# Two-layer cross-attention network with S4D convolution, top-2 experts and LoRA experts

A Trainium2 kernel in Tile, and a series of changes to it. Each change is traced through the code, then its result is given.

The kernel passes 4096 tokens, held in SBUF as eight groups `X[g]`, through two layers. In the first, `pipelined` interleaves Python generators: `attn0` does top-32 attention and writes modulated inputs into `XC[0]` (groups 0 to 3) or `XC[1]` (groups 4 to 7), `s4d_kernel` uses `XC[1]` as scratch while it builds the Toeplitz matrices `BT`, `conv` multiplies by `BT` in place, and `post0` adds the feed-forward block. Later phases scatter rows to experts through DRAM, gather and weight the results, run a second attention and finish with gated LoRA experts. TensorE fills eight PSUM banks shared by three tags, and VectorE and ScalarE empty them while GpSimd works on SBUF. Waits follow from the order in which the code issues accesses to each tile, and the tiles of one tag share `bufs` slots.

## The kernel

This version passes the check below.

~~~python
import math
from contextlib import ExitStack
import numpy as np
import concourse.bass as bass
import concourse.tile as tile
from concourse import mybir
from concourse._compat import with_exitstack
from concourse.masks import make_identity
F32 = mybir.dt.float32
I32 = mybir.dt.int32
U32 = mybir.dt.uint32
U8 = mybir.dt.uint8
AF = mybir.ActivationFunctionType
ALU = mybir.AluOpType
AX = mybir.AxisListType
PSUM = bass.MemoryType.PSUM
DRAM = bass.MemoryType.DRAM
P = 128
NT = 32
NG = 8
GT = 4
EPS = 1e-5
TAKEN = -3.0e38
MASKED = -1.0e30
E8 = 8
CAP = 512
NSLOT = E8 * CAP
PV = {}
_at = 0
for _n, _w in (
    ("log_dt", 1), ("D_skip", 1), ("g_ffn", 1), ("b_ffn", 1), ("b1", 4), ("rb1", 4),
    ("bq", 1), ("bk", 1), ("bv", 1), ("eb1", 32), ("lb1", 16), ("lb3", 16),
    ("A_re", 64), ("A_im", 64), ("C_re", 64), ("C_im", 64),
):
    PV[_n] = (_at, _w)
    _at += _w
NPV = _at
RV = {}
_at = 0
for _n, _w in (
    ("g_in", 128), ("b_in", 128), ("g_out", 128), ("b_out", 128), ("b2", 128), ("bo", 128),
    ("eb2", 1024), ("bf_in", 256), ("bf_out", 256), ("rb2", 8), ("mod_gate", 1), ("scale", 1),
):
    RV[_n] = (_at, _w)
    _at += _w
NRV = _at
def bc(ap, axis, n):
    a = ap.unsqueeze(axis)
    shape = list(a.shape)
    shape[axis] = n
    return a.to_broadcast(shape)
def pipelined(stages, beside=()):
    todo, live, beside = list(stages), [], list(beside)
    end = object()
    while todo or live:
        if todo:
            live.append(todo.pop(0))
        live = [s for s in live if next(s, end) is not end]
        beside = [s for s in beside if next(s, end) is not end]
    for s in beside:
        for _ in s:
            pass
@with_exitstack
def fused_kernel(ctx: ExitStack, tc: tile.TileContext, d, out):
    nc = tc.nc
    V, A, G, T = nc.vector, nc.scalar, nc.gpsimd, nc.tensor
    cst = ctx.enter_context(tc.tile_pool(name="cst", bufs=1))
    wk = ctx.enter_context(tc.tile_pool(name="wk", bufs=2))
    sm = ctx.enter_context(tc.tile_pool(name="sm", bufs=3))
    pst = ctx.enter_context(tc.tile_pool(name="pst", bufs=2, space=PSUM))
    psm = ctx.enter_context(tc.tile_pool(name="psm", bufs=4, space=PSUM))
    pss = ctx.enter_context(tc.tile_pool(name="pss", bufs=2, space=PSUM))
    dram = ctx.enter_context(tc.tile_pool(name="dram", bufs=1, space=DRAM))
    def pt():
        return pst.tile([P, 512], F32, tag="t", name="pt")
    def pm():
        return psm.tile([P, 512], F32, tag="m", name="pm")
    def ps():
        return pss.tile([P, 512], F32, tag="s", name="ps")
    def w4(tag, **kw):
        return wk.tile([P, GT, P], F32, tag=tag, name=tag, **kw)
    x_v = d["x"].rearrange("(n p) c -> p n c", p=P)
    ctx_v = d["ctx"].rearrange("(n p) c -> p n c", p=P)
    out_v = out.rearrange("(n p) c -> p n c", p=P)
    X = []
    for g in range(NG):
        X.append(cst.tile([P, GT, P], F32, tag=f"X{g}", name=f"X{g}"))
    ctxT = [cst.tile([96, 512], F32, tag=f"ctxT{g}", name=f"ctxT{g}") for g in range(NG)]
    nc.sync.dma_start(X[0], x_v[:, 0:GT, :])
    pv = cst.tile([P, NPV], F32, name="pv")
    nc.sync.dma_start(pv, d["pv"])
    rv = cst.tile([P, NRV], F32, name="rv")
    nc.scalar.dma_start(rv, d["rv"].to_broadcast([P, NRV]))
    def col(name, i=0):
        a, _ = PV[name]
        return pv[:, a + i : a + i + 1]
    def cols(name):
        a, w = PV[name]
        return pv[:, a : a + w]
    def row(name):
        a, w = RV[name]
        return rv[:, a : a + w]
    def load(name, shape, src, eng=nc.sync):
        t = cst.tile(shape, F32, tag=name, name=name)
        eng.dma_start(t, src)
        return t
    Wq0 = load("Wq0", [P, P], d["Wq0"])
    Wk0 = load("Wk0", [96, P], d["Wk0"])
    Wv0 = load("Wv0", [96, P], d["Wv0"])
    WF = load("WF", [P, 512], d["WF"])
    vm8 = cst.tile([P, NT, 64], U8, name="vm8")
    for b2 in range(2):
        nc.scalar.dma_start(
            vm8[64 * b2 : 64 * b2 + 64],
            bc(d["vmask"].rearrange("(n two) g -> two n g", two=2)[b2], 0, 64),
        )
    tm8 = cst.tile([P, NT], U8, name="tm8")
    nc.scalar.dma_start(tm8, d["tmask"])
    W1 = load("W1", [P, 512], d["W1"])
    W2 = load("W2", [P, 4, P], d["W2"].rearrange("(c p) e -> p c e", p=P))
    rw1 = load("rw1", [P, 512], d["rw1"])
    rw2 = load("rw2", [P, 4, E8], d["rw2"].rearrange("p (c e) -> p c e", e=E8))
    Wq1 = load("Wq1", [P, P], d["Wq1"])
    Wk1 = load("Wk1", [96, P], d["Wk1"])
    Wv1 = load("Wv1", [96, P], d["Wv1"])
    Wo1 = load("Wo1", [P, P], d["Wo1"])
    WgT = load("WgT", [P, E8], d["WgT"])
    lb2 = load("lb2", [E8, P], d["lb2"])
    ident = cst.tile([P, P], F32, name="ident")
    make_identity(nc, ident)
    ones = cst.tile([P, P], F32, name="ones")
    G.memset(ones, 1.0)
    mhalf = cst.tile([P, GT], F32, name="mhalf")
    G.memset(mhalf, -0.5)
    tri = cst.tile([P, P], F32, name="tri")
    G.affine_select(
        out=tri, in_=ones, compare_op=ALU.is_gt, fill=0.0, base=0, pattern=[[1, P]], channel_multiplier=-1
    )
    I2 = cst.tile([P, 64], F32, name="I2")
    V.tensor_tensor(I2, ident[:, 0:64], ident[:, 64:128], ALU.add)
    def block_mask(name, width, n):
        m = cst.tile([P, n], F32, tag=name, name=name)
        G.affine_select(
            out=m, in_=ones[:, 0:n], compare_op=ALU.is_ge, fill=0.0, base=0,
            pattern=[[-width, n]], channel_multiplier=1,
        )
        G.affine_select(
            out=m, in_=m, compare_op=ALU.is_ge, fill=0.0, base=width - 1,
            pattern=[[width, n]], channel_multiplier=-1,
        )
        return m
    m32 = block_mask("m32", 32, 4)
    m64 = block_mask("m64", 64, 2)
    m8 = block_mask("m8", 8, 16)
    mh = cst.tile([P, 4], F32, name="mh")
    V.tensor_reduce(mh, m8.rearrange("p (r h) -> p h r", h=4), AX.X, ALU.add)
    iota8 = cst.tile([P, E8], F32, name="iota8")
    G.iota(iota8, pattern=[[1, E8]], base=0, channel_multiplier=0, allow_small_or_imprecise_dtypes=True)
    tm4 = cst.tile([P, NT], F32, name="tm4")
    V.tensor_copy(tm4, tm8)
    V.tensor_scalar(tm4, tm4, 0.25, None, ALU.mult)
    mg = row("mod_gate")
    V.tensor_scalar(WF, WF, mg, None, ALU.mult)
    fb = cst.tile([P, 512], F32, name="fb")
    V.tensor_scalar(fb[:, 0:256], row("bf_in"), mg, None, ALU.mult)
    V.tensor_scalar(fb[:, 256:512], row("bf_out"), mg, None, ALU.mult)
    V.tensor_scalar(fb[:, 0:128], fb[:, 0:128], 1.0, None, ALU.add)
    V.tensor_scalar(fb[:, 256:384], fb[:, 256:384], 1.0, None, ALU.add)
    disp = dram.tile([NSLOT, P], F32, name="disp")
    eo_d = dram.tile([NSLOT, P], F32, name="eo_d")
    zero = cst.tile([P, 512], F32, name="zero")
    G.memset(zero, 0.0)
    nc.sync.dma_start(
        disp.rearrange("(p a b) c -> p a (b c)", p=P, b=4), bc(zero, 1, NSLOT // P // 4)
    )
    def ln_stats(src, keep=None):
        st = sm.tile([P, GT, 6], F32, tag="st", name="st")
        for j in range(GT):
            V.bn_stats(st[:, j, :], src[:, j, :])
        mv = keep if keep is not None else sm.tile([P, GT, 2], F32, tag="mv", name="mv")
        for j in range(GT):
            V.bn_aggr(mv[:, j, :], st[:, j, :])
        ve = sm.tile([P, GT], F32, tag="ve", name="ve")
        G.tensor_scalar(ve, mv[:, :, 1], EPS, None, ALU.add)
        G.tensor_tensor(mv[:, :, 1], ve, mhalf, ALU.pow)
        return mv
    def ln_apply(dst, src, mv):
        for j in range(GT):
            V.tensor_scalar(dst[:, j, :], src[:, j, :], mv[:, j, 0:1], mv[:, j, 1:2], ALU.subtract, ALU.mult)
    def to_features(src):
        t = pt()
        for j in range(GT):
            T.transpose(t[:, j * P : (j + 1) * P], src[:, j, :], ident)
        return t
    l0 = ExitStack()
    big = l0.enter_context(tc.tile_pool(name="big", bufs=1))
    stat = [big.tile([P, GT, 2], F32, tag=f"stat{g}", name=f"stat{g}") for g in range(NG)]
    cT = [big.tile([P, 512], F32, tag=f"cT{g}", name=f"cT{g}") for g in range(NG)]
    XC = [big.tile([P, P, 16], F32, tag=f"XC{h}", name=f"XC{h}") for h in range(2)]
    BT = big.tile([P, P, 64], F32, name="BT")
    def s4d_kernel():
        bt, x1 = BT.rearrange("p d l -> p (d l)"), XC[1].rearrange("p d n -> p (d n)")
        place = {}
        def s(tag, n=64, parts=P):
            at = place.setdefault(tag, sum(-(-w // 64) * 64 for w in width.values()))
            width[tag] = n
            assert at + n <= 2048
            return x1[0:parts, at : at + n]
        width = {}
        def tt(o, a, b, op, eng=G):
            eng.tensor_tensor(o, a, b, op)
            return o
        Are, Aim, Cre, Cim = (cols(n) for n in ("A_re", "A_im", "C_re", "C_im"))
        ebase = s("ebase")
        G.memset(ebase, math.e)
        fix = 1.0 - math.log(float(np.float32(math.e)))
        def exp_to(o, x, n):
            t = s("exc", n)
            G.tensor_tensor(o, ebase[:, 0:n], x, ALU.pow)
            G.tensor_scalar(t, x, fix, 1.0, ALU.mult, ALU.add)
            G.tensor_tensor(o, o, t, ALU.mult)
        dt = s("dt", 1)
        exp_to(dt, col("log_dt"), 1)
        are, th = s("are"), s("th")
        V.tensor_scalar(are, Are, dt, None, ALU.mult)
        V.tensor_scalar(th, Aim, dt, None, ALU.mult)
        er = s("er")
        exp_to(er, are, 64)
        k = s("k")
        V.tensor_scalar(k, th, 1.0 / (2 * math.pi), 12582912.0, ALU.mult, ALU.add)
        V.tensor_scalar(k, k, -12582912.0, None, ALU.add)
        c1 = 6.28125
        c2 = 0.00193500518798828125
        c3 = 2 * math.pi - c1 - c2
        for c in (c1, c2, c3):
            V.scalar_tensor_tensor(th, k, -c, th, ALU.mult, ALU.add)
        V.tensor_scalar(th, th, math.pi, -math.pi, ALU.min, ALU.max)
        sn, sh = s("sn"), s("sh")
        A.activation(sn, th, AF.Sin)
        A.activation(sh, th, AF.Sin, scale=0.5)
        cs = s("cs")
        tt(cs, sh, sh, ALU.mult)
        V.tensor_scalar(cs, cs, -2.0, 1.0, ALU.mult, ALU.add)
        zr, zi = s("zr0"), s("zi0")
        tt(zr, er, cs, ALU.mult)
        tt(zi, er, sn, ALU.mult)
        z1 = s("z1")
        V.tensor_scalar(z1, zr, -1.0, None, ALU.add)
        ta, tb = s("ta"), s("tb")
        nr, ni = s("nr"), s("ni")
        tt(ta, Cre, z1, ALU.mult)
        tt(tb, Cim, zi, ALU.mult)
        tt(nr, ta, tb, ALU.subtract)
        ta, tb = s("ta"), s("tb")
        tt(ta, Cre, zi, ALU.mult)
        tt(tb, Cim, z1, ALU.mult)
        tt(ni, ta, tb, ALU.add)
        q = s("q")
        ta, tb = s("ta"), s("tb")
        tt(ta, Are, Are, ALU.mult)
        tt(tb, Aim, Aim, ALU.mult)
        tt(q, ta, tb, ALU.add)
        V.reciprocal(q, q)
        V.tensor_scalar(q, q, 2.0, None, ALU.mult)
        yield
        Wr = bt[:, 0:4096].rearrange("p (l n) -> p l n", n=64)
        Wi = bt[:, 4096:6144].rearrange("p (l n) -> p l n", n=64)
        ta, tb = s("ta"), s("tb")
        tt(ta, nr, Are, ALU.mult)
        tt(tb, ni, Aim, ALU.mult)
        tt(ta, ta, tb, ALU.add)
        tt(Wr[:, 0, :], ta, q, ALU.mult)
        ta, tb = s("ta"), s("tb")
        tt(ta, ni, Are, ALU.mult)
        tt(tb, nr, Aim, ALU.mult)
        tt(ta, ta, tb, ALU.subtract)
        tt(Wi[:, 0, :], ta, q, ALU.mult)
        t1 = bt[:, 6144:8192].rearrange("p (l n) -> p l n", n=64)
        L = 1
        while L < 64:
            yield
            zrb, zib = bc(zr, 1, L), bc(zi, 1, L)
            tt(t1[:, 0:L], Wi[:, 0:L], zib, ALU.mult)
            tt(Wr[:, L : 2 * L], Wr[:, 0:L], zrb, ALU.mult)
            if L == 32:
                yield
            tt(Wr[:, L : 2 * L], Wr[:, L : 2 * L], t1[:, 0:L], ALU.subtract)
            if L < 32:
                tt(t1[:, 0:L], Wr[:, 0:L], zib, ALU.mult)
                tt(Wi[:, L : 2 * L], Wi[:, 0:L], zrb, ALU.mult)
                tt(Wi[:, L : 2 * L], Wi[:, L : 2 * L], t1[:, 0:L], ALU.add)
                ta, tb = s("ta"), s("tb")
                zr2, zi2 = s(f"zr{L.bit_length() % 2}"), s(f"zi{L.bit_length() % 2}")
                tt(ta, zr, zr, ALU.mult)
                tt(tb, zi, zi, ALU.mult)
                tt(zr2, ta, tb, ALU.subtract)
                tt(zi2, zr, zi, ALU.mult)
                tt(zi2, zi2, zi2, ALU.add)
                zr, zi = zr2, zi2
            L *= 2
        yield
        kp = s("kp")
        V.tensor_reduce(kp, Wr, AX.X, ALU.add)
        V.tensor_tensor(kp[:, 0:1], kp[:, 0:1], col("D_skip"), ALU.add)
        t = pt()
        T.transpose(t[0:64, 0:P], kp, ident)
        kT = s("kT", P, 64)
        V.tensor_copy(kT, t[0:64, 0:P])
        flip = s("flip", 127, 64)
        G.memset(flip, 0.0)
        G.affine_select(
            out=flip, in_=flip, compare_op=ALU.not_equal, fill=1.0, base=-63,
            pattern=[[1, 127]], channel_multiplier=1,
        )
        for l0_ in range(0, 64, 4):
            if l0_ % 16 == 0:
                yield
            t = pm()
            for i in range(4):
                l = l0_ + i
                for b2 in range(2):
                    T.matmul(
                        t[64 * b2 : 64 * b2 + 64, i * P : (i + 1) * P], flip[:, 63 - l : 127 - l], kT,
                        start=True, stop=True,
                    )
            A.copy(BT[:, :, l0_ : l0_ + 4].rearrange("p d l -> p l d"), t.rearrange("p (l d) -> p l d", l=4))
    wa = l0.enter_context(tc.tile_pool(name="wa", bufs=2))
    SC0 = 1.0 / float(np.sqrt(32).astype(np.float32))
    def attn0(g, pp, sh):
        if pp == 0:
            if g > 0:
                nc.sync.dma_start(X[g], x_v[:, GT * g : GT * g + GT, :])
            cx = wa.tile([P, GT, 96], F32, tag="cx", name="cx")
            nc.sync.dma_start(cx, ctx_v[:, GT * g : GT * g + GT, :])
            mv = ln_stats(X[g], stat[g])
            sh["xt"] = xt = w4("xt")
            ln_apply(xt, X[g], mv)
            t = pt()
            for j in range(GT):
                T.transpose(t[0:96, j * P : (j + 1) * P], cx[:, j, :], ident)
            A.copy(ctxT[g], t[0:96, :])
            t = to_features(xt)
            xT = wk.tile([P, 512], F32, tag="xT", name="xT")
            A.copy(xT, t)
            k = pm()
            T.matmul(k, Wk0, ctxT[g], start=True, stop=True)
            sh["Kz"] = Kz = wa.tile([P, 8, 4, 64], F32, tag="big", name="Kz")
            kv = k.rearrange("p (b k) -> p b k", k=64)
            for h in range(4):
                A.activation(Kz[:, :, h, :], kv, AF.Copy, scale=m32[:, h : h + 1])
            q = pm()
            T.matmul(q, Wq0, xT, start=True, stop=True)
            sh["qT"] = qT = wa.tile([P, 512], F32, tag="qT", name="qT")
            A.copy(qT, q)
            sh["mb"] = mb = wa.tile([P, GT, 64], F32, tag="mb", name="mb")
            V.tensor_scalar(mb, vm8[:, GT * g : GT * g + GT, :], -1.0, -MASKED, ALU.add, ALU.mult)
        yield
        s_ps = ps()
        for jj in range(2):
            j = 2 * pp + jj
            for b2 in range(2):
                T.matmul(
                    s_ps[64 * b2 : 64 * b2 + 64, jj * 256 : (jj + 1) * 256],
                    sh["qT"][:, j * P + 64 * b2 : j * P + 64 * b2 + 64], sh["Kz"][:, 2 * j + b2, :, :],
                    start=True, stop=True,
                )
        yield
        s = wa.tile([P, 8, 64], F32, tag="s", name="s")
        V.tensor_tensor(
            s.rearrange("p (j h) g -> p j h g", h=4), s_ps.rearrange("p (j h g) -> p j h g", j=2, h=4),
            bc(sh["mb"][:, 2 * pp : 2 * pp + 2, :], 2, 4), ALU.add,
        )
        mx = wa.tile([P, 8, 4, 8], F32, tag="mx", name="mx")
        rep = wa.tile([P, 8, 64], F32, tag="rep", name="rep")
        e = wa.tile([P, 8, 64], F32, tag="e", name="e")
        for n in range(4):
            for r in range(8):
                cur = s if n == 0 else rep
                V.max(mx[:, r, n, :], cur[:, r, :])
                V.match_replace(rep[:, r, :], mx[:, r, n, :], cur[:, r, :], TAKEN)
            if n == 0:
                V.tensor_tensor(e, s, mx[:, :, 0, 0:1].to_broadcast([P, 8, 64]), ALU.subtract)
                A.activation(e, e, AF.Exp, scale=SC0)
        V.scalar_tensor_tensor(e, rep, TAKEN, e, ALU.is_equal, ALU.mult)
        den = sm.tile([P, 8], F32, tag="den", name="den")
        V.tensor_reduce(den, e, AX.X, ALU.add)
        V.reciprocal(den, den)
        V.tensor_tensor(
            den.rearrange("p (j h) -> p j h", h=4), den.rearrange("p (j h) -> p j h", h=4),
            bc(tm4[:, GT * g + 2 * pp : GT * g + 2 * pp + 2], 2, 4), ALU.mult,
        )
        V.tensor_tensor(e, e, bc(den, 2, 64), ALU.mult)
        am = wa.tile([P, 2, 64], F32, tag="am", name="am")
        V.tensor_reduce(am, e.rearrange("p (j h) g -> p j g h", h=4), AX.X, ALU.add)
        am2 = wa.tile([P, 2, 2, 64], F32, tag="am2", name="am2")
        for b2 in range(2):
            A.activation(am2[:, :, b2, :], am, AF.Copy, scale=m64[:, b2 : b2 + 1])
        if pp == 0:
            mv = ln_stats(sh["xt"])
            sh["xl"] = xl = w4("xl")
            ln_apply(xl, sh["xt"], mv)
            G.tensor_tensor(xl, xl, bc(row("g_in"), 1, GT), ALU.mult)
            G.tensor_tensor(xl, xl, bc(row("b_in"), 1, GT), ALU.add)
        yield
        t = pt()
        for jj in range(2):
            T.transpose(t[:, jj * P : (jj + 1) * P], am2[:, jj, :, :].rearrange("p a g -> p (a g)"), ident)
        if pp == 0:
            sh["amT"] = wa.tile([P, 512], F32, tag="amT", name="amT")
        amT = sh["amT"]
        A.copy(amT[:, 256 * pp : 256 * pp + 256], t[:, 0:256])
        if pp == 0:
            return
        v = pm()
        for j in range(GT):
            T.matmul(v[:, j * P : (j + 1) * P], ctxT[g][:, j * P : (j + 1) * P], Wv0, start=True, stop=True)
        Vg = wa.tile([P, GT, P], F32, tag="Vg", name="Vg")
        A.copy(Vg.rearrange("p j c -> p (j c)"), v)
        c = pm()
        for j in range(GT):
            T.matmul(c[:, j * P : (j + 1) * P], Vg[:, j, :], amT[:, j * P : (j + 1) * P], start=True, stop=True)
        A.copy(cT[g], c)
        yield
        for p2 in range(2):
            f = film(g, p2, 0)
            xp = sh["xl"][:, 2 * p2 : 2 * p2 + 2, :]
            V.tensor_tensor(xp, xp, f[:, :, 0:128], ALU.mult)
            n = (GT * g + 2 * p2) % 16
            V.tensor_tensor(
                XC[g // 4][:, :, n : n + 2].rearrange("p d n -> p n d"), xp, f[:, :, 128:256], ALU.add
            )
    def film(g, pp, which):
        f_ps = pm()
        for jj in range(2):
            j = 2 * pp + jj
            T.matmul(
                f_ps[:, jj * 256 : (jj + 1) * 256], cT[g][:, j * P : (j + 1) * P],
                WF[:, 256 * which : 256 * which + 256], start=True, stop=True,
            )
        f = wa.tile([P, 2, 256], F32, tag="f", name="f")
        V.tensor_tensor(
            f, f_ps.rearrange("p (j c) -> p j c", j=2), bc(fb[:, 256 * which : 256 * which + 256], 1, 2), ALU.add
        )
        return f
    def conv(h):
        for d0 in range(0, P, 32):
            for b2 in range(2):
                r = slice(64 * b2, 64 * b2 + 64)
                y = pm()
                for dd in range(32):
                    T.matmul(
                        y[r, dd * 16 : (dd + 1) * 16], BT[r, d0 + dd, :], XC[h][r, d0 + dd, :],
                        start=True, stop=True,
                    )
                A.copy(XC[h][r, d0 : d0 + 32, :].rearrange("p d n -> p (d n)"), y[r, :])
                yield
    def post0(g):
        xt = w4("xt")
        ln_apply(xt, X[g], stat[g])
        xs = w4("xl")
        n0 = (GT * g) % 16
        for pp in range(2):
            f = film(g, pp, 1)
            yv = XC[g // 4][:, :, n0 + 2 * pp : n0 + 2 * pp + 2].rearrange("p d n -> p n d")
            xp = xs[:, 2 * pp : 2 * pp + 2, :]
            V.tensor_tensor(xp, yv, f[:, :, 0:128], ALU.mult)
            V.tensor_tensor(xp, xp, f[:, :, 128:256], ALU.add)
        G.tensor_tensor(xs, xt, xs, ALU.add)
        xtb = w4("xtb", bufs=3)
        G.tensor_tensor(xtb, xs, bc(row("b2"), 1, GT), ALU.add)
        mv = ln_stats(xs)
        yield
        hn = w4("hn")
        ln_apply(hn, xs, mv)
        t = to_features(hn)
        hT = wk.tile([P, 512], F32, tag="xT", name="hT")
        V.tensor_scalar(hT, t, col("g_ffn"), col("b_ffn"), ALU.mult, ALU.add)
        gl = wa.tile([P, 4, 512], F32, tag="big", name="gl")
        for c in range(4):
            h_ps = pm()
            T.matmul(h_ps, W1[:, c * P : (c + 1) * P], hT, start=True, stop=True)
            A.activation(gl[:, c, :], h_ps, AF.Gelu, bias=col("b1", c))
        yield
        o = pm()
        for j in range(GT):
            for c in range(4):
                T.matmul(
                    o[:, j * P : (j + 1) * P], gl[:, c, j * P : (j + 1) * P], W2[:, c, :],
                    start=(c == 0), stop=(c == 3),
                )
        yield
        V.tensor_tensor(xtb, o.rearrange("p (j c) -> p j c", j=GT), xtb, ALU.add)
        mv = ln_stats(xtb)
        on = w4("hn")
        ln_apply(on, xtb, mv)
        G.tensor_tensor(on, on, bc(row("g_out"), 1, GT), ALU.mult)
        G.tensor_tensor(on, on, bc(row("b_out"), 1, GT), ALU.add)
        G.tensor_tensor(X[g], X[g], on, ALU.add)
    def first_layer():
        s4d, conv0 = s4d_kernel(), conv(0)
        def halves():
            yield from s4d
        sh = [{} for _ in range(NG)]
        pipelined([attn0(g, pp, sh[g]) for g in range(4) for pp in range(2)], [s4d])
        pipelined([attn0(g, pp, sh[g]) for g in range(4, NG) for pp in range(2)], [conv0])
        pipelined([post0(g) for g in range(4)], [conv(1)])
        pipelined([post0(g) for g in range(4, NG)])
    first_layer()
    l0.close()
    if UPTO < 2:
        for g in range(NG):
            nc.sync.dma_start(out_v[:, GT * g : GT * g + GT, :], X[g])
        return
    l1 = ExitStack()
    ew = l1.enter_context(tc.tile_pool(name="ew", bufs=1))
    we = l1.enter_context(tc.tile_pool(name="we", bufs=2))
    ew1 = ew.tile([P, E8, 512], F32, name="ew1")
    ew2 = ew.tile([P, E8, 4, P], F32, name="ew2")
    for e in range(E8):
        nc.sync.dma_start(ew1[:, e, :], d["ew1"][e])
        nc.sync.dma_start(ew2[:, e, :, :], d["ew2"][e].rearrange("(c p) k -> p c k", p=P))
    ldif = ew.tile([P, NT], F32, name="ldif")
    kept = ew.tile([P, 2, NT], F32, name="kept")
    gidx = ew.tile([P, 2, NT], I32, name="gidx")
    sidx = ew.tile([P, 2, NT], I32, name="sidx")
    cum = ew.tile([P, NT + 1, E8], F32, name="cum")
    V.memset(cum[:, 0, :], 0.0)
    def route(g):
        n0, n1 = GT * g, GT * g + GT
        mv = ln_stats(X[g])
        xn = we.tile([P, GT, P], F32, tag="xn", name="xn", bufs=3)
        ln_apply(xn, X[g], mv)
        t = to_features(xn)
        xT = wk.tile([P, 512], F32, tag="xT", name="xT")
        A.copy(xT, t)
        hr = we.tile([P, 4, 512], F32, tag="h", name="hr")
        for c in range(4):
            h_ps = pm()
            T.matmul(h_ps, rw1[:, c * P : (c + 1) * P], xT, start=True, stop=True)
            A.activation(hr[:, c, :], h_ps, AF.Relu, bias=col("rb1", c))
        l_ps = ps()
        for j in range(GT):
            for c in range(4):
                T.matmul(
                    l_ps[:, j * E8 : (j + 1) * E8], hr[:, c, j * P : (j + 1) * P], rw2[:, c, :],
                    start=(c == 0), stop=(c == 3),
                )
        lg = sm.tile([P, GT, E8], F32, tag="lg", name="lg")
        V.tensor_tensor(
            lg, l_ps[:, 0 : GT * E8].rearrange("p (j e) -> p j e", e=E8), bc(row("rb2"), 1, GT), ALU.add
        )
        mx, oh, ef = top2(lg)
        V.tensor_tensor(ldif[:, n0:n1], mx[:, :, 1], mx[:, :, 0], ALU.subtract)
        sel = sm.tile([P, GT, E8], F32, tag="sel", name="sel")
        V.tensor_tensor(sel, oh[:, 0], oh[:, 1], ALU.add)
        for j in range(GT):
            V.tensor_tensor(cum[:, n0 + j + 1, :], cum[:, n0 + j, :], sel[:, j, :], ALU.add)
        p_ps = ps()
        T.matmul(p_ps[:, 0 : GT * E8], tri, sel.rearrange("p j e -> p (j e)"), start=True, stop=False)
        T.matmul(
            p_ps[:, 0 : GT * E8], ones, cum[:, n0:n1, :].rearrange("p j e -> p (j e)"), start=False, stop=True
        )
        po = sm.tile([P, 2, GT, E8], F32, tag="po", name="po")
        V.tensor_tensor(
            po, oh, bc(p_ps[:, 0 : GT * E8].rearrange("p (j e) -> p j e", e=E8), 1, 2), ALU.mult
        )
        pos = sm.tile([P, 2, GT], F32, tag="pos", name="pos")
        V.tensor_reduce(pos, po, AX.X, ALU.add)
        V.tensor_scalar(kept[:, :, n0:n1], pos, float(CAP), None, ALU.is_lt)
        pc = sm.tile([P, 2, GT], F32, tag="pc", name="pc")
        V.tensor_scalar(pc, pos, CAP - 1.0, None, ALU.min)
        V.scalar_tensor_tensor(pc, ef, float(CAP), pc, ALU.mult, ALU.add)
        V.tensor_copy(gidx[:, :, n0:n1], pc)
        V.tensor_scalar(pos, pos, float(CAP), 65536.0, ALU.is_ge, ALU.mult)
        V.tensor_tensor(pos, pos, pc, ALU.add)
        V.tensor_copy(sidx[:, :, n0:n1], pos)
        for j in range(GT):
            for k in range(2):
                scatter(xn[:, j, :], sidx[:, k, n0 + j : n0 + j + 1])
    def top2(lg):
        mx = sm.tile([P, GT, 8], F32, tag="mx8", name="mx8")
        ix = sm.tile([P, GT, 8], U32, tag="ix8", name="ix8")
        for j in range(GT):
            V.max(mx[:, j, :], lg[:, j, :])
            V.max_index(ix[:, j, :], mx[:, j, :], lg[:, j, :])
        ef = sm.tile([P, 2, GT], F32, tag="ef", name="ef")
        V.tensor_copy(ef, ix[:, :, 0:2].rearrange("p j k -> p k j"))
        oh = sm.tile([P, 2, GT, E8], F32, tag="oh", name="oh")
        for k in range(2):
            V.tensor_tensor(oh[:, k], bc(iota8, 1, GT), bc(ef[:, k, :], 2, E8), ALU.is_equal)
        return mx, oh, ef
    scattered = []
    def scatter(rows, idx):
        q = G.indirect_dma_start(
            out=disp[:, :], out_offset=bass.IndirectOffsetOnAxis(ap=idx, axis=0),
            in_=rows, in_offset=None, bounds_check=NSLOT - 1, oob_is_err=False,
        )
        for o in scattered:
            tc.declare_no_dep(q.ins, o.ins, reason="every slot is written by one token at most")
        scattered.append(q)
    def expert(e):
        dx = we.tile([P, 4, P], F32, tag="dx", name="dx")
        nc.sync.dma_start(dx, disp[e * CAP : (e + 1) * CAP, :].rearrange("(s p) c -> p s c", p=P))
        t = to_features(dx)
        dT = wk.tile([P, 512], F32, tag="xT", name="dT")
        V.tensor_copy(dT, t)
        h = we.tile([P, 4, 512], F32, tag="h", name="h")
        for c in range(4):
            h_ps = pm()
            T.matmul(h_ps, ew1[:, e, c * P : (c + 1) * P], dT, start=True, stop=True)
            if c % 2:
                V.tensor_scalar(h[:, c, :], h_ps, col("eb1", 4 * e + c), 0.0, ALU.add, ALU.max)
            else:
                A.activation(h[:, c, :], h_ps, AF.Relu, bias=col("eb1", 4 * e + c))
        o = pm()
        for j in range(4):
            for c in range(4):
                T.matmul(
                    o[:, j * P : (j + 1) * P], h[:, c, j * P : (j + 1) * P], ew2[:, e, c, :],
                    start=(c == 0), stop=(c == 3),
                )
        eo = we.tile([P, 4, P], F32, tag="eo", name="eo")
        V.tensor_tensor(
            eo, o.rearrange("p (j c) -> p j c", j=4), bc(row("eb2")[:, e * P : (e + 1) * P], 1, 4), ALU.add
        )
        nc.sync.dma_start(eo_d[e * CAP : (e + 1) * CAP, :].rearrange("(s p) c -> p s c", p=P), eo)
    def pair_weights(dif, n, pool):
        w = pool.tile([P, 2, n], F32, tag="pw", name="pw")
        A.activation(w[:, 1, :], dif, AF.Exp)
        V.tensor_scalar(w[:, 0, :], w[:, 1, :], 1.0, None, ALU.add)
        V.reciprocal(w[:, 0, :], w[:, 0, :])
        V.tensor_tensor(w[:, 1, :], w[:, 1, :], w[:, 0, :], ALU.mult)
        return w
    def combine(g, w):
        for j in range(GT):
            n = GT * g + j
            for k in range(2):
                ga = we.tile([P, P], F32, tag="ga", name="ga", bufs=8)
                G.indirect_dma_start(
                    out=ga, out_offset=None, in_=eo_d[:, :],
                    in_offset=bass.IndirectOffsetOnAxis(ap=gidx[:, k, n : n + 1], axis=0),
                    bounds_check=NSLOT - 1, oob_is_err=False,
                )
                V.scalar_tensor_tensor(X[g][:, j, :], ga, w[:, k, n : n + 1], X[g][:, j, :], ALU.mult, ALU.add)
    for g in range(NG):
        route(g)
    for e in range(E8):
        expert(e)
    w = pair_weights(ldif, NT, ew)
    V.tensor_tensor(w, w, kept, ALU.mult)
    for g in range(NG):
        combine(g, w)
    l1.close()
    if UPTO < 3:
        for g in range(NG):
            nc.sync.dma_start(out_v[:, GT * g : GT * g + GT, :], X[g])
        return
    lw = ctx.enter_context(tc.tile_pool(name="lw", bufs=1))
    W1e = lw.tile([P, E8, 256], F32, name="W1e")
    W3e = lw.tile([P, E8, 256], F32, name="W3e")
    W2e = lw.tile([P, E8, 2, P], F32, name="W2e")
    nc.sync.dma_start(W1e, d["lW1"].rearrange("p (e h) -> p e h", e=E8))
    nc.sync.dma_start(W3e, d["lW3"].rearrange("p (e h) -> p e h", e=E8))
    nc.sync.dma_start(W2e, d["lW2"].rearrange("p (e c h) -> p e c h", e=E8, c=2))
    with tc.tile_pool(name="lora", bufs=1) as lp:
        lo = {}
        for n in ("A1", "B1", "A2", "B2", "A3", "B3"):
            w_ = d["l" + n].shape[1]
            lo[n] = lp.tile([16, E8, w_ // E8], F32, name="l" + n)
            nc.scalar.dma_start(lo[n], d["l" + n].rearrange("r (e k) -> r e k", e=E8))
        for e in range(0, E8, 2):
            for W, a_, b_ in ((W1e, "A1", "B1"), (W3e, "A3", "B3")):
                u = pm()
                for i in range(2):
                    T.matmul(u[:, 256 * i : 256 * i + 256], lo[a_][:, e + i, :], lo[b_][:, e + i, :], start=True, stop=True)
                wv = W[:, e : e + 2, :].rearrange("p e h -> p (e h)")
                V.tensor_tensor(wv, u, wv, ALU.add)
            u = pm()
            for i in range(2):
                for c in range(2):
                    at = (2 * i + c) * P
                    T.matmul(
                        u[:, at : at + P], lo["A2"][:, e + i, c * P : (c + 1) * P], lo["B2"][:, e + i, :],
                        start=True, stop=True,
                    )
            wv = W2e[:, e : e + 2].rearrange("p e c h -> p (e c h)")
            V.tensor_tensor(wv, u, wv, ALU.add)
    rms = lw.tile([P, 4], F32, name="rms")
    V.tensor_scalar(rms, m32, row("scale"), None, ALU.mult)
    l2 = ExitStack()
    wf = l2.enter_context(tc.tile_pool(name="wf", bufs=2))
    w1 = l2.enter_context(tc.tile_pool(name="wf1", bufs=1))
    vmk = w1.tile([P, 8, 2, 8], F32, name="vmk")
    for a in range(2):
        V.tensor_copy(vmk[:, :, a, :], m64[:, a : a + 1].unsqueeze(2).to_broadcast([P, 8, 8]))
    smk = w1.tile([P, 4, 2, 2], F32, name="smk")
    for a in range(2):
        V.tensor_copy(smk[:, :, a, :], m64[:, a : a + 1].unsqueeze(2).to_broadcast([P, 4, 2]))
    Vz = [w1.tile([P, 8, 16, 9], F32, tag=f"Vz{i}", name=f"Vz{i}") for i in range(2)]
    for i in range(2):
        V.tensor_copy(
            Vz[i][:, :, :, 8], bc(vmk[:, :, :, 0].rearrange("p a b -> p (a b)"), 1, 8)
        )
    def attn1(g):
        mv = ln_stats(X[g])
        xn = w4("xt")
        ln_apply(xn, X[g], mv)
        G.tensor_tensor(X[g], X[g], bc(row("bo"), 1, GT), ALU.add)
        t = to_features(xn)
        xT = wk.tile([P, 512], F32, tag="xT", name="xT")
        A.copy(xT, t)
        q = pm()
        T.matmul(q, Wq1, xT, start=True, stop=True)
        qb = wf.tile([P, 512], F32, tag="qb", name="qb")
        A.activation(qb, q, AF.Identity, bias=col("bq"))
        k = pm()
        T.matmul(k, Wk1, ctxT[g], start=True, stop=True)
        kb = wf.tile([P, 512], F32, tag="kb", name="kb")
        A.activation(kb, k, AF.Identity, bias=col("bk"))
        Qz = wf.tile([P, 8, 4, 64], F32, tag="Qz", name="Qz")
        Kz = wf.tile([P, 8, 4, 64], F32, tag="Kz", name="Kz")
        for i in range(4):
            V.tensor_scalar(
                Qz[:, :, i, :], qb.rearrange("p (b q) -> p b q", q=64), rms[:, i : i + 1], None, ALU.mult
            )
            V.tensor_scalar(
                Kz[:, :, i, :], kb.rearrange("p (b q) -> p b q", q=64), mh[:, i : i + 1], None, ALU.mult
            )
        vz = Vz[g % 2]
        for b0 in range(0, 8, 4):
            v = pm()
            for b in range(4):
                for i in range(2):
                    T.matmul(
                        v[64 * i : 64 * i + 64, b * P : (b + 1) * P],
                        ctxT[g][:, (b0 + b) * 64 : (b0 + b) * 64 + 64], Wv1, start=True, stop=True,
                    )
            for b in range(4):
                V.tensor_tensor(
                    vz[:, b0 + b, :, 0:8], v[:, b * P : (b + 1) * P].rearrange("p (h c) -> p h c", c=8),
                    vmk.rearrange("p a b c -> p (a b) c"), ALU.mult,
                )
        o_all = pm()
        for j in range(GT):
            av = pss.tile([P, 2, 144], F32, tag="s", name="av")
            for bb in range(2):
                b = 2 * j + bb
                s_ps = pm()
                for rr in range(2):
                    T.matmul(
                        s_ps[:, rr * 256 : (rr + 1) * 256], Qz[:, b, 2 * rr : 2 * rr + 2, :], Kz[:, b, :, :],
                        start=True, stop=True,
                    )
                sv = s_ps.rearrange("p (h k) -> p h k", k=64)
                mxs = sm.tile([P, 8], F32, tag="mxs", name="mxs")
                V.tensor_reduce(mxs, sv, AX.X, ALU.max)
                e = wf.tile([P, 8, 64], F32, tag="e1", name="e1")
                V.tensor_tensor(e, sv, bc(mxs, 2, 64), ALU.subtract)
                A.activation(e, e, AF.Exp)
                ef = e.rearrange("p h k -> p (h k)")
                t = pt()
                for i in range(4):
                    T.transpose(t[:, i * P : (i + 1) * P], ef[:, i * P : (i + 1) * P], ident)
                eT = wf.tile([P, 512], F32, tag="eT", name="eT")
                A.copy(eT, t)
                vb = vz[:, b].rearrange("p (rr r2 hp h2) c -> p rr hp r2 (h2 c)", rr=2, r2=2, hp=2)
                for i in range(4):
                    T.matmul(
                        av[:, bb, i * 36 : (i + 1) * 36], eT[:, i * P : (i + 1) * P], vb[:, i // 2, i % 2, :, :],
                        start=True, stop=True,
                    )
            a9 = av.rearrange("p b (h c) -> p (b h) c", c=9)
            rc = sm.tile([P, 2, 16], F32, tag="rc", name="rc")
            V.reciprocal(rc.rearrange("p b h -> p (b h)"), a9[:, :, 8])
            V.tensor_tensor(rc, rc, bc(smk.rearrange("p a b c -> p (a b c)"), 1, 2), ALU.mult)
            on = wf.tile([P, 2, P], F32, tag="on", name="on")
            V.tensor_tensor(
                on.rearrange("p b (h c) -> p (b h) c", c=8), a9[:, :, 0:8],
                bc(rc.rearrange("p b h -> p (b h)"), 2, 8), ALU.mult,
            )
            for bb in range(2):
                T.matmul(
                    o_all[:, (2 * j + bb) * 64 : (2 * j + bb) * 64 + 64], on[:, bb, :], I2, start=True, stop=True
                )
        oT = wf.tile([P, 512], F32, tag="oT", name="oT")
        A.activation(oT, o_all, AF.Identity, bias=col("bv"))
        o = pm()
        for j in range(GT):
            T.matmul(o[:, j * P : (j + 1) * P], oT[:, j * P : (j + 1) * P], Wo1, start=True, stop=True)
        V.tensor_tensor(X[g], o.rearrange("p (j c) -> p j c", j=GT), X[g], ALU.add)
    for g in range(NG):
        attn1(g)
    l2.close()
    if UPTO < 4:
        for g in range(NG):
            nc.sync.dma_start(out_v[:, GT * g : GT * g + GT, :], X[g])
        return
    wg = ctx.enter_context(tc.tile_pool(name="wg", bufs=2))
    def ffn1(g):
        mv = ln_stats(X[g])
        xn = w4("xt")
        ln_apply(xn, X[g], mv)
        t = to_features(xn)
        xT = wk.tile([P, 512], F32, tag="xT", name="xT")
        A.copy(xT, t)
        l_ps = ps()
        for j in range(GT):
            T.matmul(l_ps[:, j * E8 : (j + 1) * E8], xT[:, j * P : (j + 1) * P], WgT, start=True, stop=True)
        lg = sm.tile([P, GT, E8], F32, tag="lg", name="lg")
        V.tensor_copy(lg, l_ps[:, 0 : GT * E8].rearrange("p (j e) -> p j e", e=E8))
        mx, oh, _ = top2(lg)
        dif = sm.tile([P, GT], F32, tag="dif", name="dif")
        V.tensor_tensor(dif, mx[:, :, 1], mx[:, :, 0], ALU.subtract)
        w = pair_weights(dif, GT, sm)
        V.tensor_tensor(oh, oh, bc(w, 3, E8), ALU.mult)
        gate = sm.tile([P, GT, E8], F32, tag="gate", name="gate")
        V.tensor_tensor(gate, oh[:, 0], oh[:, 1], ALU.add)
        t = ps()
        for j in range(GT):
            T.transpose(t[0:E8, j * P : (j + 1) * P], gate[:, j, :], ident)
        gT = wg.tile([E8, 512], F32, tag="gT", name="gT")
        V.tensor_copy(gT, t[0:E8, :])
        b_ps = pm()
        for j in range(GT):
            T.matmul(b_ps[:, j * P : (j + 1) * P], gT[:, j * P : (j + 1) * P], lb2, start=True, stop=True)
        V.tensor_tensor(X[g], b_ps.rearrange("p (j c) -> p j c", j=GT), X[g], ALU.add)
        for e in range(E8):
            gg = wg.tile([P, 2, 512], F32, tag="gg", name="gg")
            for c in range(2):
                h1 = pm()
                T.matmul(h1, W1e[:, e, c * P : (c + 1) * P], xT, start=True, stop=True)
                h3 = pm()
                T.matmul(h3, W3e[:, e, c * P : (c + 1) * P], xT, start=True, stop=True)
                s1 = wg.tile([P, 512], F32, tag="s1", name="s1", bufs=3)
                A.activation(s1, h1, AF.Silu, bias=col("lb1", 2 * e + c))
                V.scalar_tensor_tensor(gg[:, c, :], h3, col("lb3", 2 * e + c), s1, ALU.add, ALU.mult)
            y = pss.tile([P, 512], F32, tag="s", name="y")
            for j in range(GT):
                for c in range(2):
                    T.matmul(
                        y[:, j * P : (j + 1) * P], gg[:, c, j * P : (j + 1) * P], W2e[:, e, c, :],
                        start=(c == 0), stop=(c == 1),
                    )
            yg = wg.tile([P, GT, P], F32, tag="yg", name="yg", bufs=3)
            V.tensor_tensor(yg, y.rearrange("p (j c) -> p j c", j=GT), bc(gate[:, :, e], 2, P), ALU.mult)
            G.tensor_tensor(X[g], X[g], yg, ALU.add)
        nc.sync.dma_start(out_v[:, GT * g : GT * g + GT, :], X[g])
    for g in range(NG):
        ffn1(g)
UPTO = 4
_SHAPE = (64, 64, 128)
def _layout(i):
    f = lambda n: np.asarray(i[n])
    a0, f0, a1, f1 = "L0_xattn_", "L0_ffn_", "L1_xattn_", "L1_ffn_"
    def chunks(v):
        return v.reshape(-1, P).T
    order = np.arange(P).reshape(2, 2, 2, 2, 8).transpose(0, 2, 1, 3, 4).ravel()
    vec = {
        "log_dt": f(a0 + "log_dt")[:, None], "D_skip": f(a0 + "D_skip")[:, None],
        "g_ffn": f(a0 + "g_ffn")[:, None], "b_ffn": f(a0 + "b_ffn")[:, None],
        "b1": chunks(f(a0 + "b1")), "rb1": chunks(f(f0 + "rb1")),
        "bq": f(a1 + "bq")[:, None], "bk": f(a1 + "bk")[:, None], "bv": f(a1 + "bv")[order][:, None],
        "eb1": chunks(f(f0 + "eb1").ravel()), "lb1": chunks(f(f1 + "b1").ravel()),
        "lb3": chunks(f(f1 + "b3").ravel()),
        "A_re": f(a0 + "A_re"), "A_im": f(a0 + "A_im"), "C_re": f(a0 + "C_re"), "C_im": f(a0 + "C_im"),
    }
    rows = {
        "g_in": f(a0 + "g_norm_in"), "b_in": f(a0 + "b_norm_in"), "g_out": f(a0 + "g_norm_out"),
        "b_out": f(a0 + "b_norm_out"), "b2": f(a0 + "b2"), "bo": f(a1 + "bo"), "eb2": f(f0 + "eb2").ravel(),
        "bf_in": f(a0 + "b_film_in"), "bf_out": f(a0 + "b_film_out"), "rb2": f(f0 + "rb2"),
        "mod_gate": f(a0 + "mod_gate").reshape(1), "scale": f(a1 + "scale").reshape(1),
    }
    d = {
        "x": f("x").reshape(-1, P),
        "ctx": f("ctx_768").reshape(-1, 96),
        "tmask": f("mask_BxS_bf1").reshape(NT, P).T.view(np.uint8),
        "vmask": f("mask_BxS2_bf1").view(np.uint8),
        "pv": np.concatenate([vec[n] for n in PV], axis=1),
        "rv": np.concatenate([rows[n] for n in RV])[None, :],
        "Wq0": f(a0 + "Wq"), "Wk0": f(a0 + "Wk"), "Wv0": f(a0 + "Wv"),
        "WF": np.concatenate([f(a0 + "W_film_in"), f(a0 + "W_film_out")], axis=1),
        "W1": f(a0 + "W1"), "W2": f(a0 + "W2"),
        "rw1": f(f0 + "rw1"),
        "rw2": f(f0 + "rw2").reshape(4, P, E8).transpose(1, 0, 2).reshape(P, -1),
        "ew1": f(f0 + "ew1"), "ew2": f(f0 + "ew2"),
        "Wq1": f(a1 + "Wq"), "Wk1": f(a1 + "Wk"), "Wv1": f(a1 + "Wv"), "Wo1": f(a1 + "Wo")[order],
        "WgT": f(f1 + "Wg").T, "lb2": f(f1 + "b2"),
        "lW1": f(f1 + "W1").transpose(2, 0, 1).reshape(P, -1),
        "lW3": f(f1 + "W3").transpose(2, 0, 1).reshape(P, -1),
        "lW2": f(f1 + "W2").reshape(E8, P, 2, P).transpose(3, 0, 2, 1).reshape(P, -1),
        "lA1": f(f1 + "A1").transpose(1, 0, 2).reshape(16, -1),
        "lA2": f(f1 + "A2").transpose(1, 0, 2).reshape(16, -1),
        "lA3": f(f1 + "A3").transpose(1, 0, 2).reshape(16, -1),
        "lB1": f(f1 + "B1").transpose(2, 0, 1).reshape(16, -1),
        "lB2": f(f1 + "B2").transpose(2, 0, 1).reshape(16, -1),
        "lB3": f(f1 + "B3").transpose(2, 0, 1).reshape(16, -1),
    }
    return {k: np.ascontiguousarray(v) for k, v in d.items()}
def kernel(**inputs):
    import concourse.bacc as bacc
    from concourse.bass_utils import run_bass_kernel_spmd
    arrays = {f"in_{k}": v for k, v in _layout(inputs).items()}
    nc = bacc.Bacc("TRN2", target_bir_lowering=False, num_devices=1)
    d = {
        k[3:]: nc.dram_tensor(k, v.shape, mybir.dt.from_np(v.dtype), kind="ExternalInput").ap()
        for k, v in arrays.items()
    }
    out = nc.dram_tensor("out_0", (NT * P, P), F32, kind="ExternalOutput").ap()
    with tile.TileContext(nc) as tc:
        fused_kernel(tc, d, out)
    r = run_bass_kernel_spmd(nc, [arrays], core_ids=[0])
    return r.results[0]["out_0"].reshape(_SHAPE)
~~~

## The check

Each version is built for the chip and then run in the instruction-level simulator with its race detector on. The run must end, and the outputs must be finite and agree with the reference within bounds. A version can fail by a data race (a PSUM bank conflict among them), a semaphore race, a deadlock, NaN or inf, wrong values, a read of memory that it has not written, or a refusal by the build. The simulator fills memory that was never written with NaN and refuses most reads of bytes that still belong to an earlier tile. Tile gives a tile its slot at its first write; tiles of one tag take their slots in the order in which the code first writes them, while other ready work may be reordered; a deadlock over slots is found when the kernel is built.

## Change 1, to the kernel above

~~~diff
--- before.py
+++ after.py
@@ -429,6 +429,7 @@
             V.tensor_tensor(
                 XC[g // 4][:, :, n : n + 2].rearrange("p d n -> p n d"), xp, f[:, :, 128:256], ALU.add
             )
+        sh["done"] = True
     def film(g, pp, which):
         f_ps = pm()
         for jj in range(2):
@@ -453,7 +454,7 @@
                         start=True, stop=True,
                     )
                 A.copy(XC[h][r, d0 : d0 + 32, :].rearrange("p d n -> p (d n)"), y[r, :])
-                yield
+            yield
     def post0(g):
         xt = w4("xt")
         ln_apply(xt, X[g], stat[g])
@@ -496,16 +497,19 @@
         G.tensor_tensor(on, on, bc(row("g_out"), 1, GT), ALU.mult)
         G.tensor_tensor(on, on, bc(row("b_out"), 1, GT), ALU.add)
         G.tensor_tensor(X[g], X[g], on, ALU.add)
-    def first_layer():
-        s4d, conv0 = s4d_kernel(), conv(0)
-        def halves():
-            yield from s4d
-        sh = [{} for _ in range(NG)]
-        pipelined([attn0(g, pp, sh[g]) for g in range(4) for pp in range(2)], [s4d])
-        pipelined([attn0(g, pp, sh[g]) for g in range(4, NG) for pp in range(2)], [conv0])
-        pipelined([post0(g) for g in range(4)], [conv(1)])
-        pipelined([post0(g) for g in range(4, NG)])
-    first_layer()
+    def convolutions():
+        yield from s4d_kernel()
+        for h in range(2):
+            while "done" not in shared[4 * h + 3]:
+                yield
+            yield from conv(h)
+    shared = [{} for _ in range(NG)]
+    pipelined(
+        [attn0(g, pp, shared[g]) for g in range(NG) for pp in range(2)]
+        + [iter(()), iter(())] + [post0(g) for g in range(4)],
+        [convolutions()],
+    )
+    pipelined([post0(g) for g in range(4, NG)])
     l0.close()
     if UPTO < 2:
         for g in range(NG):
~~~

The change merges both attention halves, the s4d kernel, both convolutions and the first four `post0` stages into one `pipelined` call, with two empty stages before `post0` and a "done" flag gating `conv`. Two things are to be checked: whether `s4d_kernel` issues its last read of `flip` and `kT` before `attn0` writes `XC[1]`, and whether `post0` finds free slots of tags `xl` and `f`.

`pipelined` starts one stage per round, advances the live stages oldest first, and only then steps `convolutions`. Counting rounds from 0, `attn0` of group 4 with `pp` 1 is stage 9, and its fifth segment, the write of `XC[1]`, falls in round 13. `s4d_kernel` yields once after `q`, seven times in the doubling loop, once before `kp` and four times at `l0_ % 16 == 0`. It has 14 segments, and the last, passes `l0_` 48 to 60, is issued in round 13 behind that write.

`kT` occupies elements 1344 to 1471 of the flattened `XC[1]`, `flip` 1472 to 1598. The write takes elements 0 to 3 of every 16, so 32 columns of each. The matmuls therefore read attention data, and `BT` columns 48 to 63 are wrong.

Group 6's `xl` is last read in round 17, and `post0(0)` starts in round 18 with its `f` tiles ahead of group 7's in round 19. Every slot is released by work issued earlier, so the build ends and both convolutions use the false `BT`.

Verdict: it gives wrong values.

Result: the version gave wrong values.

~~~text
output 0 (64, 64, 128): relative error 3.667e-01 (under 2e-2 is asked for); farthest at (45, 58, 51): -8.996081352233887 for 0.8484641313552856
~~~

## Change 2, to the kernel above

~~~diff
--- before.py
+++ after.py
@@ -278,7 +278,8 @@
         t1 = bt[:, 6144:8192].rearrange("p (l n) -> p l n", n=64)
         L = 1
         while L < 64:
-            yield
+            if L > 4:
+                yield
             zrb, zib = bc(zr, 1, L), bc(zi, 1, L)
             tt(t1[:, 0:L], Wi[:, 0:L], zib, ALU.mult)
             tt(Wr[:, L : 2 * L], Wr[:, 0:L], zrb, ALU.mult)
~~~

The change drops the `yield` before the doubling steps with `L` of 1, 2 and 4 in `s4d_kernel`, so those steps are issued in one turn. Two things are to be checked: whether the scratch in `XC[1]` and `t1` is still read before each overwrite, and whether `s4d_kernel` still ends before `attn0` of group 4 writes `XC[1]`.

Each doubling step with `L` below 32 writes `t1[:, 0:L]`, reads it in the subtraction into `Wr`, writes it again and reads it in the addition into `Wi`. `ta` and `tb` are read by `tt(zr2, ta, tb, ALU.subtract)` before the next step writes them. `L` of 1 writes `zr1` and `zi1`, `L` of 2 writes `zr0` and `zi0`, `L` of 4 writes `zr1` again, and the last readers of each pair stand in the step before its overwrite. These accesses keep their issue order, from which the waits are derived; a `yield` supplies none. Groups 0 to 3, which run beside them, write `XC[0]` and not `XC[1]`, since `g // 4` is 0. Every scratch value is read before it is replaced.

Ten yields remain: one after `q`, four in the doubling loop, one before `kp`, four in the `BT` loop. That makes 11 segments, the last in round 10. The first `pipelined` call lasts 12 rounds, because stage 7 reaches its fifth segment in round 11. Group 4 belongs to the second call, so its write of `XC[1]` comes after `s4d_kernel` has ended.

Verdict: it passes the check.

Result: the version passed the check.

## Change 3, to the kernel above

~~~diff
--- before.py
+++ after.py
@@ -313,7 +313,7 @@
             pattern=[[1, 127]], channel_multiplier=1,
         )
         for l0_ in range(0, 64, 4):
-            if l0_ % 16 == 0:
+            if l0_ % 32 == 0:
                 yield
             t = pm()
             for i in range(4):
~~~

The change makes the loop that fills `BT` yield every eight passes instead of every four, so each turn issues twice as many matmul groups and copies. Two things are to be checked: whether each `pm()` tile is copied out before its slot is written again, and whether `kp` has taken all it needs from `Wr` before the copies overwrite `BT`.

Each pass takes one `pm()` tile, fills it with eight matmuls and issues one `A.copy` directly after them. A turn of eight passes sends eight tiles through the four slots of tag `m`. The fifth tile waits for the first tile's `A.copy`, which depends only on work issued before it, so nothing waits on later work. Inside a tile the eight outputs are disjoint, and all have `start=True`; the Trainium skill's page "PSUM — Partial Sum Buffer" says that this clears written-bits and not data, so the pieces stay intact.

`V.tensor_reduce(kp, Wr, AX.X, ALU.add)` is the last read of the scratch held in `BT`, because `Wi` and `t1` were last used at `L` of 32. `kp` goes through `T.transpose` into `kT`, the matmuls read `kT`, and `A.copy` reads their output. Every `A.copy` into `BT` is therefore behind the reduction by data. `kp`, `kT` and `flip` lie in `XC[1]`, which groups 0 to 3 do not write, and the 12 segments fit the 12 rounds of the first call.

Verdict: it passes the check.

Result: the version passed the check.

## Change 4, to the kernel above

~~~diff
--- before.py
+++ after.py
@@ -429,6 +429,7 @@
             V.tensor_tensor(
                 XC[g // 4][:, :, n : n + 2].rearrange("p d n -> p n d"), xp, f[:, :, 128:256], ALU.add
             )
+        sh["done"] = True
     def film(g, pp, which):
         f_ps = pm()
         for jj in range(2):
@@ -453,7 +454,7 @@
                         start=True, stop=True,
                     )
                 A.copy(XC[h][r, d0 : d0 + 32, :].rearrange("p d n -> p (d n)"), y[r, :])
-                yield
+            yield
     def post0(g):
         xt = w4("xt")
         ln_apply(xt, X[g], stat[g])
@@ -496,16 +497,18 @@
         G.tensor_tensor(on, on, bc(row("g_out"), 1, GT), ALU.mult)
         G.tensor_tensor(on, on, bc(row("b_out"), 1, GT), ALU.add)
         G.tensor_tensor(X[g], X[g], on, ALU.add)
-    def first_layer():
-        s4d, conv0 = s4d_kernel(), conv(0)
-        def halves():
-            yield from s4d
-        sh = [{} for _ in range(NG)]
-        pipelined([attn0(g, pp, sh[g]) for g in range(4) for pp in range(2)], [s4d])
-        pipelined([attn0(g, pp, sh[g]) for g in range(4, NG) for pp in range(2)], [conv0])
-        pipelined([post0(g) for g in range(4)], [conv(1)])
-        pipelined([post0(g) for g in range(4, NG)])
-    first_layer()
+    def convolutions():
+        yield from s4d_kernel()
+        for h in range(2):
+            while "done" not in shared[4 * h + 3]:
+                yield
+            yield from conv(h)
+    shared = [{} for _ in range(NG)]
+    pipelined(
+        [attn0(g, pp, shared[g]) for g in range(NG) for pp in range(2)] + [post0(g) for g in range(4)],
+        [convolutions()],
+    )
+    pipelined([post0(g) for g in range(4, NG)])
     l0.close()
     if UPTO < 2:
         for g in range(NG):
~~~

The change runs all `attn0` stages and the first four `post0` stages in one `pipelined` call beside a single `convolutions` generator gated by "done" flags. Two things are to be checked: whether the `xl` and `f` slots that the first `post0` needs can be released without work queued behind it, and whether `s4d_kernel` finishes with `flip` and `kT` before `attn0` writes `XC[1]`.

Stage 13, `attn0` of group 6 with `pp` 1, reads its `xl` tile in its fifth segment, in round 17. Stage 14 writes group 7's `xl` in round 16, and `post0(0)`, stage 16, asks for a third `xl`, its `xs`, in the same round. The tag has two slots, so `xs` waits. `post0(0)` also writes two `f` tiles, filling both `f` slots, and their reader `V.tensor_tensor(xp, yv, f[:, :, 0:128], ALU.mult)` writes into `xs`.

Group 6's `xl` is released only after the multiply in stage 13, which needs the next `f` in tag order. That `f` waits for the two held by `post0(0)`, those wait for `xs`, and `xs` waits for group 6's `xl`. Group 7's `f` tiles stand further back, so the circle is closed.

`s4d_kernel` has 14 segments, and the last reads `flip` and `kT` in round 13, behind group 4's write of `XC[1]`. `conv(0)` also issues its last block behind `post0(0)` in round 16. Both spoil values, but slots are settled while the kernel is built, so the deadlock is met first.

Verdict: it deadlocks.

Result: the version deadlocked.

~~~text
DeadlockException: Deadlock detected!
Tile xl_2746 (needed by I-2752, InstTensorTensor from kernel.py::467) is waiting for a slot of tag 'xl' (without tag= or offset=, a tile's tag is its name) of pool 'wk' (bufs=2); all of that tag's slots are held by xl_2317, xl_2729.
Tile f_2848 (needed by I-2849, InstTensorTensor from kernel.py::442) is waiting for a slot of tag 'f' (without tag= or offset=, a tile's tag is its name) of pool 'wa' (bufs=2); all of that tag's slots are held by f_2750, f_2757.
Tile xt_3066 (needed by I-3067, InstTensorScalarPtr from kernel.py::189) is waiting for a slot of tag 'xt' (without tag= or offset=, a tile's tag is its name) of pool 'wk' (bufs=2); all of that tag's slots are held by xt_2741, xt_2971.
[cut]
~~~

## Change 5, to the kernel above

~~~diff
--- before.py
+++ after.py
@@ -453,7 +453,7 @@
                         start=True, stop=True,
                     )
                 A.copy(XC[h][r, d0 : d0 + 32, :].rearrange("p d n -> p (d n)"), y[r, :])
-                yield
+            yield
     def post0(g):
         xt = w4("xt")
         ln_apply(xt, X[g], stat[g])
~~~

The change moves the `yield` in `conv` out of the `b2` loop, so each turn issues both partition halves of a block of 32 channels. Two things are to be checked: whether each `y` is copied out before its `psm` slot is reused, and whether every in-place write of `XC[h]` comes after the matmuls that read those columns and before `post0` reads them.

Each turn now takes two `y` tiles from the four slots of tag `m`. Every `y` gets 32 matmuls of 16 columns each, 512 columns on 64 partitions, and its only reader, `A.copy`, is issued directly after them. A later tile waits for such an earlier copy or for a reader in `s4d_kernel`, `attn0` or `post0`. Those stand directly after their matmuls too, except that of `o` in `post0`, which comes a segment later; until then `o` holds one of the four slots, and its reader needs only `o` and `xtb`. All 32 matmuls carry `start=True` on disjoint columns, and none accumulates, so each `y` is complete when it is copied.

The copy into `XC[h][r, d0 : d0 + 32, :]` reads all of `y[r, :]`, so it follows the 32 matmuls that read those same columns. The half `b2` of 0 touches partitions 0 to 63 and the half `b2` of 1 touches 64 to 127, and blocks of `d0` are disjoint, so no copy changes another matmul's input. `conv(0)` now needs five calls and the second `pipelined` call lasts 12 rounds; `post0` reads `XC[0]` in the third. `conv(1)` needs five of the third call's seven rounds, and `post0` of groups 4 to 7 reads `XC[1]` in the fourth. Every read finds finished columns.

Verdict: it passes the check.

Result: the version passed the check.

## Change 6, to the kernel above

~~~diff
--- before.py
+++ after.py
@@ -244,6 +244,7 @@
         zr, zi = s("zr0"), s("zi0")
         tt(zr, er, cs, ALU.mult)
         tt(zi, er, sn, ALU.mult)
+        yield
         z1 = s("z1")
         V.tensor_scalar(z1, zr, -1.0, None, ALU.add)
         ta, tb = s("ta"), s("tb")
@@ -429,6 +430,7 @@
             V.tensor_tensor(
                 XC[g // 4][:, :, n : n + 2].rearrange("p d n -> p n d"), xp, f[:, :, 128:256], ALU.add
             )
+        sh["done"] = True
     def film(g, pp, which):
         f_ps = pm()
         for jj in range(2):
@@ -453,7 +455,7 @@
                         start=True, stop=True,
                     )
                 A.copy(XC[h][r, d0 : d0 + 32, :].rearrange("p d n -> p (d n)"), y[r, :])
-                yield
+            yield
     def post0(g):
         xt = w4("xt")
         ln_apply(xt, X[g], stat[g])
@@ -496,16 +498,19 @@
         G.tensor_tensor(on, on, bc(row("g_out"), 1, GT), ALU.mult)
         G.tensor_tensor(on, on, bc(row("b_out"), 1, GT), ALU.add)
         G.tensor_tensor(X[g], X[g], on, ALU.add)
-    def first_layer():
-        s4d, conv0 = s4d_kernel(), conv(0)
-        def halves():
-            yield from s4d
-        sh = [{} for _ in range(NG)]
-        pipelined([attn0(g, pp, sh[g]) for g in range(4) for pp in range(2)], [s4d])
-        pipelined([attn0(g, pp, sh[g]) for g in range(4, NG) for pp in range(2)], [conv0])
-        pipelined([post0(g) for g in range(4)], [conv(1)])
-        pipelined([post0(g) for g in range(4, NG)])
-    first_layer()
+    def convolutions():
+        yield from s4d_kernel()
+        for h in range(2):
+            while "done" not in shared[4 * h + 3]:
+                yield
+            yield from conv(h)
+    shared = [{} for _ in range(NG)]
+    pipelined(
+        [attn0(g, pp, shared[g]) for g in range(NG) for pp in range(2)]
+        + [iter(()), iter(())] + [post0(g) for g in range(4)],
+        [convolutions()],
+    )
+    pipelined([post0(g) for g in range(4, NG)])
     l0.close()
     if UPTO < 2:
         for g in range(NG):
~~~

The change merges the first layer up to the first four `post0` stages into one `pipelined` call with "done" flags and two empty stages before `post0`, and adds a `yield` to `s4d_kernel` after `zi` is formed. Two things are to be checked: whether `post0` can take its `xl` and `f` slots once the attention stages drain, and whether `s4d_kernel` issues every read of its `XC[1]` scratch before `attn0` writes there.

One stage enters per round, so after 16 `attn0` stages and two empty ones `post0(0)` begins in round 18. Group 6's `xl` is last read by stage 13 in round 17. Group 7's is last read by stage 15 in round 19, where that stage runs ahead of `post0(1)`. Each pair of `f` tiles is consumed in the segment that writes it. The slots come free through work issued earlier.

`s4d_kernel` now yields twice up to `q`, seven times in the doubling loop, once before `kp` and four times in the `BT` loop: 14 yields, 15 segments. Segments 14 and 15 hold passes `l0_` 32 to 44 and 48 to 60 and fall in rounds 13 and 14. Stage 9, `attn0` of group 4, writes `XC[1]` in round 13, before `convolutions` is stepped.

That write takes elements 0 to 3 of every 16, and `kT` begins at element 1344 and `flip` at 1472, both multiples of 16. A quarter of `kT` is gone when eight passes still have to read it, so `BT` columns 32 to 63 are built from attention data.

Verdict: it gives wrong values.

Result: the version gave wrong values.

~~~text
output 0 (64, 64, 128): relative error 5.193e-01 (under 2e-2 is asked for); farthest at (1, 43, 32): -4.420173645019531 for 5.977734565734863
~~~

## Change 7, on top of change 2

~~~diff
--- before.py
+++ after.py
@@ -430,6 +430,7 @@
             V.tensor_tensor(
                 XC[g // 4][:, :, n : n + 2].rearrange("p d n -> p n d"), xp, f[:, :, 128:256], ALU.add
             )
+        sh["done"] = True
     def film(g, pp, which):
         f_ps = pm()
         for jj in range(2):
@@ -454,7 +455,7 @@
                         start=True, stop=True,
                     )
                 A.copy(XC[h][r, d0 : d0 + 32, :].rearrange("p d n -> p (d n)"), y[r, :])
-                yield
+            yield
     def post0(g):
         xt = w4("xt")
         ln_apply(xt, X[g], stat[g])
@@ -497,16 +498,18 @@
         G.tensor_tensor(on, on, bc(row("g_out"), 1, GT), ALU.mult)
         G.tensor_tensor(on, on, bc(row("b_out"), 1, GT), ALU.add)
         G.tensor_tensor(X[g], X[g], on, ALU.add)
-    def first_layer():
-        s4d, conv0 = s4d_kernel(), conv(0)
-        def halves():
-            yield from s4d
-        sh = [{} for _ in range(NG)]
-        pipelined([attn0(g, pp, sh[g]) for g in range(4) for pp in range(2)], [s4d])
-        pipelined([attn0(g, pp, sh[g]) for g in range(4, NG) for pp in range(2)], [conv0])
-        pipelined([post0(g) for g in range(4)], [conv(1)])
-        pipelined([post0(g) for g in range(4, NG)])
-    first_layer()
+    def convolutions():
+        yield from s4d_kernel()
+        for h in range(2):
+            while "done" not in shared[4 * h + 3]:
+                yield
+            yield from conv(h)
+    shared = [{} for _ in range(NG)]
+    pipelined(
+        [attn0(g, pp, shared[g]) for g in range(NG) for pp in range(2)] + [post0(g) for g in range(4)],
+        [convolutions()],
+    )
+    pipelined([post0(g) for g in range(4, NG)])
     l0.close()
     if UPTO < 2:
         for g in range(NG):
~~~

The change puts all `attn0` stages, directly followed by four `post0` stages, into one `pipelined` call beside a `convolutions` generator that waits on "done" flags. Two things are to be checked: whether `s4d_kernel` is through with `XC[1]` before `attn0` of group 4 writes it, and whether the first `post0` can obtain its `xl` slot while later `attn0` work still needs `f` slots.

The version it starts from yields once after `q`, four times in the doubling loop, once before `kp` and four times in the `BT` loop. That gives 11 segments, and the last reads of `flip` and `kT` are issued in round 10. `attn0` of group 4 writes `XC[1]` as stage 9, segment five, in round 13. This place holds.

In round 16 three things meet on tag `xl`, which has two slots. Group 6's tile is still to be read by stage 13 in round 17, stage 14 writes group 7's tile, and `post0(0)`, stage 16, asks for a third as `xs`. In that segment `post0(0)` also calls `film` twice, and its two `f` tiles take both slots of tag `f`.

Those `f` tiles are released by the operations that write `xs`, which has no slot. `xs` needs the slot of group 6's `xl`, whose reader in stage 13 multiplies by an `f` tile standing next behind these two in the tag's order. That tile needs a slot held by `post0(0)`. Group 7's `xl` is last read in round 19, behind further `f` tiles, so neither slot is ever released.

Verdict: it deadlocks.

Result: the version deadlocked.

~~~text
DeadlockException: Deadlock detected!
Tile xl_2814 (needed by I-2820, InstTensorTensor from kernel.py::468) is waiting for a slot of tag 'xl' (without tag= or offset=, a tile's tag is its name) of pool 'wk' (bufs=2); all of that tag's slots are held by xl_2453, xl_2797.
Tile f_2848 (needed by I-2849, InstTensorTensor from kernel.py::443) is waiting for a slot of tag 'f' (without tag= or offset=, a tile's tag is its name) of pool 'wa' (bufs=2); all of that tag's slots are held by f_2818, f_2825.
Tile xt_3066 (needed by I-3067, InstTensorScalarPtr from kernel.py::189) is waiting for a slot of tag 'xt' (without tag= or offset=, a tile's tag is its name) of pool 'wk' (bufs=2); all of that tag's slots are held by xt_2809, xt_2971.
[cut]
~~~

## Change 8, on top of change 2

~~~diff
--- before.py
+++ after.py
@@ -430,6 +430,7 @@
             V.tensor_tensor(
                 XC[g // 4][:, :, n : n + 2].rearrange("p d n -> p n d"), xp, f[:, :, 128:256], ALU.add
             )
+        sh["done"] = True
     def film(g, pp, which):
         f_ps = pm()
         for jj in range(2):
@@ -454,7 +455,7 @@
                         start=True, stop=True,
                     )
                 A.copy(XC[h][r, d0 : d0 + 32, :].rearrange("p d n -> p (d n)"), y[r, :])
-                yield
+            yield
     def post0(g):
         xt = w4("xt")
         ln_apply(xt, X[g], stat[g])
@@ -497,16 +498,19 @@
         G.tensor_tensor(on, on, bc(row("g_out"), 1, GT), ALU.mult)
         G.tensor_tensor(on, on, bc(row("b_out"), 1, GT), ALU.add)
         G.tensor_tensor(X[g], X[g], on, ALU.add)
-    def first_layer():
-        s4d, conv0 = s4d_kernel(), conv(0)
-        def halves():
-            yield from s4d
-        sh = [{} for _ in range(NG)]
-        pipelined([attn0(g, pp, sh[g]) for g in range(4) for pp in range(2)], [s4d])
-        pipelined([attn0(g, pp, sh[g]) for g in range(4, NG) for pp in range(2)], [conv0])
-        pipelined([post0(g) for g in range(4)], [conv(1)])
-        pipelined([post0(g) for g in range(4, NG)])
-    first_layer()
+    def convolutions():
+        yield from s4d_kernel()
+        for h in range(2):
+            while "done" not in shared[4 * h + 3]:
+                yield
+            yield from conv(h)
+    shared = [{} for _ in range(NG)]
+    pipelined(
+        [attn0(g, pp, shared[g]) for g in range(NG) for pp in range(2)]
+        + [iter(()), iter(())] + [post0(g) for g in range(4)],
+        [convolutions()],
+    )
+    pipelined([post0(g) for g in range(4, NG)])
     l0.close()
     if UPTO < 2:
         for g in range(NG):
~~~

The change merges the first layer up to the first four `post0` stages into one `pipelined` call, with two empty stages between the `attn0` and `post0` stages and a `convolutions` generator gated by "done" flags. Two things are to be checked: whether the readers of the `xl` tile that `post0` replaces are issued before it, and whether `s4d_kernel` issues its last reads of `flip` and `kT` before `attn0` writes `XC[1]`.

An empty iterator uses up one round, so after 16 `attn0` stages and two empty ones `post0(0)` starts in round 18. Group 6's `xl` is last read by stage 13 in round 17. Group 7's is last read by stage 15 in round 19, where that stage runs ahead of `post0(1)`. The `f` pairs come in the order group 6, `post0(0)`, group 7, and each is consumed in the segment that writes it. Every slot is released by work issued earlier.

With ten yields `s4d_kernel` has 11 segments, and passes `l0_` 48 to 60 are issued in round 10. Group 4 first writes `XC[1]` in round 13, so the reads of `flip` and `kT` precede it and the write waits for them. `conv(0)` runs in rounds 11 to 14, before `post0(0)` reads `XC[0]`. `conv(1)` starts in round 19, once group 7 has set its flag, and ends before the second `pipelined` call reads `XC[1]`.

Verdict: it passes the check.

Result: the version passed the check.
